# A change to a kernel

A Trainium2 kernel in Tile. Each change is traced through the code before it is run; then its result is given, and at the end why.

## The inputs

From the reference program:

~~~python
kernel_name = 'mk_conv_seq_d2_conv_nchw64_a23f2e'
~~~

The reference program's inputs, by name, type and shape:

~~~text
x: float32 [16, 64, 128, 128]
L0_conv_w1: float32 [64, 64, 20, 20]
L1_conv_gn1_w: float32 [64]
L1_conv_gn1_b: float32 [64]
L1_conv_afno_w1: float32 [2, 4, 16, 16]
L1_conv_afno_b1: float32 [2, 4, 16]
L1_conv_afno_w2: float32 [2, 4, 16, 16]
L1_conv_afno_b2: float32 [2, 4, 16]
L1_conv_gn2_w: float32 [64]
L1_conv_gn2_b: float32 [64]
L1_conv_fe_w: float32 [64, 64]
L1_conv_fe_b: float32 [64]
L1_conv_g1_w: float32 [128, 64]
L1_conv_g1_b: float32 [128]
L1_conv_bn1_g: float32 [128]
L1_conv_bn1_b: float32 [128]
L1_conv_bn1_rm: float32 [128]
L1_conv_bn1_rv: float32 [128]
L1_conv_ca_w1: float32 [8, 128]
L1_conv_ca_b1: float32 [8]
L1_conv_ca_w2: float32 [128, 8]
L1_conv_ca_b2: float32 [128]
L1_conv_g2_w: float32 [64, 128]
L1_conv_g2_b: float32 [64]
L1_conv_bn2_g: float32 [64]
L1_conv_bn2_b: float32 [64]
L1_conv_bn2_rm: float32 [64]
L1_conv_bn2_rv: float32 [64]
L1_conv_g3_w: float32 [16, 64]
L1_conv_g3_b: float32 [16]
L1_conv_shared_w: float32 [2, 64, 64]
L1_conv_shared_b: float32 [2, 64]
L1_conv_expert_w: float32 [16, 64, 64]
L1_conv_expert_b: float32 [16, 64]
~~~

## The kernel

This version passes the check below. Parts that the changes do not touch are left out, as marked.

~~~python
import math
from collections import deque
from contextlib import ExitStack
import numpy as np
import concourse.bass as bass
import concourse.tile as tile
from concourse import mybir
from concourse._compat import with_exitstack
F32 = mybir.dt.float32
AF = mybir.ActivationFunctionType
ALU = mybir.AluOpType
AX = mybir.AxisListType
PSUM = bass.MemoryType.PSUM
DRAM = bass.MemoryType.DRAM
NB, C, N = 16, 64, 128
K = 20
NM = K * K
CH = 100
MD = 32
W1 = 64
NE, TOPK = 16, 4
EPS = 1e-5
HR, KC = 52, 105
KU = KC + 2
CL = C // 2
NSL = 8
(V_FEB, V_GN2W, V_GN2B, V_G1B, V_BN1G, V_BN1B, V_BN1M, V_BN1V, V_CAB1, V_CAB2, V_G2B, V_BN2G,
 V_BN2B, V_BN2M, V_BN2V) = range(15)
V_B1, V_SHB, V_EXB = 15, 17, 19
V_N = V_EXB + NE
def blur_matrix(n):
    x = np.arange(-4, 5, dtype=np.float32)
    k = np.exp(np.float32(-0.5) * x ** 2)
    k = (k / k.sum()).astype(np.float64)
    m = np.zeros((n, n))
    for i in range(n):
        for t in range(9):
            m[i, min(max(i + t - 4, 0), n - 1)] += k[t]
    return m
def constant_tables():
    th = 2 * np.pi / N
    n, k20, m32 = np.arange(N), np.arange(K), np.arange(MD)
    mask = (np.abs(np.fft.fftfreq(N)) <= 0.25).astype(np.float64)
    blur = blur_matrix(N)
    ang = th * np.outer(n, k20)
    fwd1 = np.zeros((N, W1))
    fwd1[:, :2 * K] = np.stack([np.cos(ang), np.sin(ang)], -1).reshape(N, 2 * K)
    fwd2 = np.zeros((N, K, 2, W1))
    for k1 in range(K):
        ph = ang + th * (k1 + k20)[None, :]
        fwd2[:, k1, 0, :K] = 0.5 * (np.cos(ang) - np.sin(ph))
        fwd2[:, k1, 1, :K] = 0.5 * (-np.sin(ang) - np.cos(ph))
    fwd2[..., K:2 * K] = fwd2[..., (-k20) % K]
    e = np.exp(1j * th * np.outer(n, np.arange(K + 1)))
    e1, e2 = blur @ e, mask[:, None] * (blur @ e)
    a32 = th * np.outer(m32, n)
    inv1, inv2 = np.zeros((128, 2, N)), np.zeros((KU, N))
    for r in (0, 64):
        inv1[r:r + 32, 0], inv1[r + 32:r + 64, 0] = np.cos(a32), -np.sin(a32)
        inv1[r:r + 21, 1], inv1[r + 32:r + 52, 1] = e1.real.T, -e1.imag.T[1:]
    cj = np.where(m32 == 0, 1.0, 2.0)[:, None] / N
    inv2[:32], inv2[32:64] = cj * np.cos(a32), -cj * np.sin(a32)
    inv2[64:85], inv2[85:105] = e2.real.T, -e2.imag.T[1:]
    inv2[KC], inv2[KC + 1] = inv2[:32].sum(0), inv2[32:64].sum(0)
    c, s = np.cos(a32).sum(0), np.sin(a32).sum(0)
    bias = np.array([[c, s], [-s, c]])
    by_half = lambda t: t.reshape(-1, 2, 2, N // 2).transpose(0, 1, 3, 2).reshape(-1, 2 * N)
    inv1, bias = by_half(inv1), by_half(bias)
    fm = np.exp(-1j * th * np.outer(m32, n))
    p1, q1, p2, q2 = fm @ e1, fm @ e1.conj(), fm @ e2, fm @ e2.conj()
    spec = np.zeros((K, K, MD, MD), complex)
    f1 = np.concatenate([e1.real, e1.imag[:, 1:]], 1)
    f2 = np.concatenate([e2.real, e2.imag[:, 1:], np.ones((N, 1))], 1)
    r1, r2 = np.linalg.qr(f1, mode="r"), np.linalg.qr(f2, mode="r")
    m1, m2 = e1.mean(0), e2.mean(0)
    mean, dev = np.zeros((K, K)), np.zeros((41 * 42, K, K))
    for k2 in range(K):
        for k1 in range(K):
            spec[k2, k1] = 0.5 * (
                np.outer(p1[:, k1], p2[:, k2]) + np.outer(q1[:, k1], q2[:, k2])
                + 1j * np.outer(p1[:, k1 + 1], p2[:, k2 + 1])
                - 1j * np.outer(q1[:, k1 + 1], q2[:, k2 + 1])
            )
            mean[k2, k1] = (m1[k1] * m2[k2] + 1j * m1[k1 + 1] * m2[k2 + 1]).real
            z = np.zeros((41, 42))
            z[k1, k2] += 1
            if k1 and k2:
                z[20 + k1, 20 + k2] -= 1
            z[k1 + 1, 21 + k2] -= 1
            z[21 + k1, k2 + 1] -= 1
            z[0, 41] -= mean[k2, k1]
            dev[:, k2, k1] = (r1 @ z @ r2.T).ravel()
    k2s = np.argsort(k20 % 2, kind="stable")
    spec = spec[k2s].swapaxes(2, 3).reshape(NM, MD * MD) / N
    spec = np.stack([spec.real, spec.imag], 1)
    mean, dev = mean[k2s], dev[:, k2s]
    dev = np.triu(np.linalg.qr(dev.reshape(41 * 42, NM), mode="r")) / N
    def chunked(a):
        a = a.reshape(4, CH, -1)
        return a.transpose(1, 0, 2)
    sel = np.zeros((CH, 5, 32))
    for loc in range(5):
        sel[loc * K + k20, loc, k20] = 1
    half = np.arange(128) % 64
    grp = (half[:, None] // 8 == half[None, :] // 8) / 16.0
    e_, f_ = np.meshgrid(np.arange(NE), np.arange(NE), indexing="ij")
    pick = np.concatenate([f_ < e_, f_ == e_, np.broadcast_to(np.arange(TOPK), (NE, TOPK)),
                           64 * np.arange(NE)[:, None]], 1)
    out = {
        "fwd1": fwd1,
        "fwd2": fwd2.reshape(N, 2 * K * W1),
        "inv1": inv1,
        "inv2": inv2,
        "bias": bias,
        "spec": chunked(spec.reshape(NM, 2 * MD * MD)),
        "dev": chunked(dev.T.copy()),
        "mean": chunked(np.repeat(mean.reshape(NM, 1), C, 1)),
        "blurc": np.concatenate([blur_matrix(C).T * 2.0 ** -14] * 2),
        "sel": sel.reshape(CH, 5 * 32),
        "grp": grp,
        "pick": pick,
        "half": half[:, None],
        "ident": half[:, None] == np.arange(C)[None, :],
    }
    return {k: np.ascontiguousarray(v, dtype=np.float32) for k, v in out.items()}
@with_exitstack
def hartley_afno_moe_kernel(ctx: ExitStack, tc: tile.TileContext, a: dict, out: bass.AP):
    nc = tc.nc
    P = 128
    const = ctx.enter_context(tc.tile_pool(name="const", bufs=1))
    dram = ctx.enter_context(tc.tile_pool(name="dram", bufs=1, space=DRAM))
    def load(pool, name, shape, eng=None):
        t = pool.tile(shape, F32, name=name + "_sb", tag=name)
        src = a[name]
        if len(shape) == 3 and len(src.shape) == 2:
            src = src.rearrange("p (a b) -> p a b", b=shape[2])
        (eng or nc.sync).dma_start(t, src)
        return t
    on_modes = ExitStack()
    otp = on_modes.enter_context(tc.tile_pool(name="ot", bufs=1, side="right"))
    ot = otp.tile([CH, 4, NB * C], F32, name="ot")
    od = dram.tile([NB, K, C, K], F32, name="od")
    ond = dram.tile([NB, K, C, K], F32, name="ond")
    gs1 = const.tile([P, 2, NB], F32, name="gs1")
    o1d = dram.tile([NB, 2, C, MD * MD], F32, name="o1d")
    exd = dram.tile([NE, C, C + 1], F32, name="exd")
    with tc.tile_pool(name="modes", bufs=1) as mp:
        x2 = mp.tile([P, 2, NB, NM], F32, name="x2")
        wk = mp.tile([P, K // 2 + 1, K, C], F32, name="wk")
        gb = blur_matrix(NB)
        with tc.tile_pool(name="f_x", bufs=10) as xp, tc.tile_pool(name="f_t", bufs=2) as tp, \
                tc.tile_pool(name="f_c", bufs=1) as fc, \
                tc.tile_pool(name="f_p1", bufs=4, space=PSUM) as pp1, \
                tc.tile_pool(name="f_p2", bufs=2, space=PSUM) as pp2:
            fwd1 = load(fc, "fwd1", [P, W1], nc.gpsimd)
            fwd2 = None
            wn = fc.tile([P, K, C], F32, name="wn")
            seen = set()
            def along_columns(b, t1):
                ps = pp2.tile([P, K // 2, W1], F32, name="ps2")
                for m in range(K // 2):
                    for t in range(2):
                        for h in range(2):
                            j = 2 * (2 * m + h) + t
                            nc.tensor.matmul(ps[h * C:(h + 1) * C, m, :], lhsT=t1[:, j, :],
                                             rhs=fwd2[:, j, :], start=(t == 0), stop=(t == 1))
                pn = tp.tile([P, K // 2, K], F32, name="pn")
                nc.scalar.copy(pn, ps[:, :, K:2 * K])
                xm = tp.tile([P, K, K], F32, name="xm")
                for half, op in ((0, ALU.add), (1, ALU.subtract)):
                    to = xm[half * C:(half + 1) * C]
                    nc.vector.tensor_tensor(to[:, 0:1], ps[0:C, 0:1, 0:K], pn[0:C, 0:1], op)
                    nc.vector.tensor_tensor(to[:, 2:K:2], ps[0:C, 1:, 0:K],
                                            pn[0:C, K // 2 - 1:0:-1], op)
                    nc.vector.tensor_tensor(to[:, 1:K:2], ps[C:P, :, 0:K],
                                            pn[C:P, ::-1], op)
                xf = xm.rearrange("p a b -> p (a b)")
                for bo in range(NB):
                    g = float(gb[bo, b])
                    if g == 0.0:
                        continue
                    to = x2[:, 0, bo, :]
                    if bo in seen:
                        nc.vector.scalar_tensor_tensor(to, xf, g, to, ALU.mult, ALU.add)
                    else:
                        nc.vector.tensor_scalar(to, xf, g, None, ALU.mult)
                        seen.add(bo)
                    if not gb[bo, b + 1:].any():
                        nc.scalar.mul(x2[0:C, 1, bo], x2[C:P, 0, bo], -1.0)
                        nc.scalar.copy(x2[C:P, 1, bo], x2[0:C, 0, bo])
            behind = None
            for b in range(NB):
                t1 = tp.tile([P, 2 * K, C], F32, name="t1")
                for c0 in range(0, C, 8):
                    xt = xp.tile([P, 8, N], F32, name="xt")
                    nc.sync.dma_start(xt, a["x"][b, :, c0:c0 + 8])
                    ps = pp1.tile([P, 8, W1], F32, name="ps1")
                    for i in range(8):
                        for h in range(2):
                            cols = slice(h * 64, (h + 1) * 64)
                            nc.tensor.matmul(ps[cols, i, :], lhsT=xt[:, i, cols],
                                             rhs=fwd1, start=True, stop=True)
                    src = ps[:, :, 0:2 * K].rearrange("p c j -> p j c")
                    nc.scalar.copy(t1[:, :, c0:c0 + 8], src)
                    if c0 == 8 and behind:
                        along_columns(*behind)
                behind = (b, t1)
                fwd2 = fwd2 or load(fc, "fwd2", [P, 2 * K, W1])
                if 0 < b <= K // 2 + 1:
                    k = b - 1
                    nc.scalar.copy(wk[C:P, k, 0], wn[C:P, 0])
                    nc.scalar.copy(wk[C:P, k, 1:K], wn[C:P, K - 1:0:-1])
                if b <= K // 2:
                    nc.sync.dma_start(wk[0:C, b], a["w"][b])
                    nc.sync.dma_start(wn[C:P], a["w"][(-b) % K])
            along_columns(*behind)
        sc = on_modes.enter_context(tc.tile_pool(name="s_c", bufs=1, side="right"))
        blurc = load(sc, "blurc", [P, C])
        dev = load(sc, "dev", [CH, 4, NM])
        mean = load(sc, "mean", [CH, 4, C])
        gn1 = load(sc, "gn1", [P, 2, C])
        ident = load(sc, "ident", [P, C])
        sel = load(sc, "sel", [CH, 5, 32])
        w1 = load(sc, "w1", [P, 2, P])
        vec = load(const, "vec", [P, V_N])
        spec = load(sc, "spec", [CH, 4, 2 * MD * MD])
        exw = load(sc, "exw", [P, C, NE])
        with tc.tile_pool(name="m_o", bufs=1) as op, \
                tc.tile_pool(name="m_p", bufs=2, space=PSUM) as pp, \
                tc.tile_pool(name="m_p2", bufs=4, space=PSUM) as pp2:
            om = [op.tile([P, NB, NM // 2], F32, name=f"om{h}") for h in range(2)]
            lok, upk = (t[h * C:(h + 1) * C].rearrange("o b (k2 k1) -> o k1 k2 b", k1=K)
                        for h, t in enumerate(om))
            for k1 in range(K // 2 + 1):
                ps = pp.tile([P, K // 2, 2, NB, 2], F32, name="psm")
                for m in range(K // 2):
                    k = k1 * K + 2 * m
                    for h in range(2):
                        nc.tensor.matmul(ps[h * C:(h + 1) * C, m].rearrange("p a b q -> p (a b q)"),
                                         lhsT=wk[:, k1, 2 * m + h, :], rhs=x2[:, :, :, k:k + 2],
                                         start=True, stop=True)
                lo, up = ps[0:C, :, :, :, 0], ps[C:P, :, :, :, 1]
                nc.scalar.copy(lok[:, k1], lo[:, :, 0])
                nc.vector.tensor_copy(upk[:, k1], up[:, :, 0])
                if k1 % (K // 2):
                    nc.scalar.copy(lok[:, K - k1, 0:1], lo[:, 0:1, 1])
                    nc.scalar.copy(lok[:, K - k1, K // 2 - 1:0:-1], lo[:, 1:, 1])
                    nc.vector.tensor_copy(upk[:, K - k1, ::-1], up[:, :, 1])
            for b0 in range(0, NB, 8):
                for cc in range(2):
                    pq = [pp2.tile([CH, 8, C], F32, name="pst") for h in range(2)]
                    for i in range(8):
                        for h, (m0, m1) in ((0, (0, C)), (1, (C, CH)), (1, (0, C)), (0, (C, CH))):
                            g = slice(h * C, (h + 1) * C)
                            nc.tensor.matmul(pq[h][m0:m1, i, :],
                                             lhsT=om[h][g, b0 + i, cc * CH + m0:cc * CH + m1],
                                             rhs=blurc[g], start=True, stop=True)
                    for h in range(2):
                        dst = ot[:, 2 * h + cc, b0 * C:(b0 + 8) * C]
                        src = pq[h].rearrange("p b c -> p (b c)")
                        if h:
                            nc.scalar.copy(dst, src)
                        else:
                            nc.vector.tensor_copy(dst, src)
    s3 = ctx.enter_context(ExitStack())
    pool = lambda name, bufs, **kw: s3.enter_context(tc.tile_pool(name=name, bufs=bufs, **kw))
    kp, smp, sp = pool("k", 1), pool("small", 2), pool("spc", 2)
    v2 = load(kp, "v2", [P, 2, C])
    v2a = kp.tile([P, 2, 2, CL], F32, name="v2a")
    v2b = kp.tile([P, 2, 2, CL], F32, name="v2b")
    b2 = kp.tile([2, C], F32, name="b2t")
    for ri in range(2):
        nc.sync.dma_start(b2[ri:ri + 1], a["b2"][32 * ri:32 * ri + 1, 0:C])
    bias = load(kp, "bias", [2, 2, N])
    b2r = kp.tile([P, 2, C], F32, name="b2r")
    b2x = dram.tile([2, N, C], F32, name="b2x")
    inv1 = load(kp, "inv1", [P, 2, N])
    inv2 = load(kp, "inv2", [KU, N])
    grp = load(kp, "grp", [P, P])
    few = load(kp, "few", [P, P])
    fe2 = kp.tile([P, C], F32, name="fe2")
    shw = kp.tile([P, 2, C], F32, name="shw2")
    shd = a["shw"].rearrange("p (k o) -> p k o", k=2)
    for hf in range(2):
        rows = slice(hf * C, (hf + 1) * C)
        nc.sync.dma_start(fe2[rows], a["few"][rows, rows])
        nc.sync.dma_start(shw[rows], shd[rows, :, rows])
    g1w = load(kp, "g1w", [P, P])
    ca1 = load(kp, "ca1", [P, 8])
    ca2 = load(kp, "ca2", [8, P])
    g2w = load(kp, "g2w", [P, C])
    g3w = load(kp, "g3w", [C, NE])
    g3b = load(kp, "g3b", [P, NE])
    pick = load(kp, "pick", [NE, 2 * NE + TOPK + 1])
    half_at = load(kp, "half", [P, 1])
    ones_e = kp.tile([NE, P], F32, name="ones_e")
    nc.vector.memset(ones_e, 1.0)
    bm = kp.tile([P, CL, KC], F32, name="bm")
    nc.gpsimd.memset(bm, 0.0)
    mhalf = const.tile([P, 1], F32, name="mhalf")
    nc.vector.memset(mhalf, -0.5)
    root_e = kp.tile([P, TOPK], F32, name="root_e")
    nc.vector.memset(root_e, math.exp(0.5))
    col = lambda i, p=P: vec[0:p, i:i + 1]
    with tc.tile_pool(name="s_w", bufs=2) as sw, tc.tile_pool(name="s_o", bufs=1) as so, \
            tc.tile_pool(name="s_p1", bufs=3, space=PSUM) as pp1, \
            tc.tile_pool(name="s_p2", bufs=2, space=PSUM) as pp2, \
            tc.tile_pool(name="s_p3", bufs=2, space=PSUM) as pp3:
        ones = sc.tile([P, C], F32, name="ones")
        nc.vector.memset(ones, 1.0)
        ext = sc.tile([C, NE, C + 1], F32, name="ext")
        nc.gpsimd.tensor_copy(ext[:, :, 0:C], exw[0:C].rearrange("p o e -> p e o"))
        nc.gpsimd.tensor_copy(ext[:, :, C], vec[0:C, V_EXB:V_EXB + NE])
        nc.gpsimd.dma_start(exd.rearrange("e i o -> i e o"), ext)
        HB, HG = NB // 2, NB // 2 * 8
        QB = NB // 4
        st = sc.tile([P, QB * C], F32, name="st")
        ok = so.tile([P, QB, C, K], F32, name="ok")
        onk = so.tile([P, QB, C, K], F32, name="onk")
        nc.gpsimd.memset(onk, 0.0)
        psm = pp1.tile([P, 512], F32, name="psd")
        halves = [(slice(h * C, (h + 1) * C), slice(h * 512, (h + 1) * 512)) for h in range(2)]
        for kc in range(4):
            for g, cols in halves:
                nc.tensor.matmul(psm[g], lhsT=mean[:, kc, :], rhs=ot[:, kc, cols],
                                 start=(kc == 0), stop=(kc == 3))
        sqs = []
        for g, cols in halves:
            sq = sw.tile([CH, 4, 512], F32, name="sq")
            sqs.append(sq)
            for rc in range(4):
                ps = pp2.tile([P, 512], F32, name="psx")
                for kc in range(rc, 4):
                    nc.tensor.matmul(ps[:CH], lhsT=dev[:, kc, rc * CH:(rc + 1) * CH],
                                     rhs=ot[:, kc, cols], start=(kc == rc), stop=(kc == 3))
                nc.scalar.activation(sq[:, rc], ps[:CH], AF.Square)
        psv = pp1.tile([P, 512], F32, name="psd")
        for rc in range(4):
            for (g, cols), sq in zip(halves, sqs):
                nc.tensor.matmul(psv[g], lhsT=ones[:CH], rhs=sq[:, rc], start=(rc == 0), stop=(rc == 3))
        wc = sc.tile([P, 2, C], F32, name="wc")
        nc.scalar.copy(wc[0:C, 0], w1[0:C, 0, 0:C])
        nc.scalar.copy(wc[0:C, 1], w1[0:C, 1, 0:C])
        nc.scalar.mul(wc[C:P, 0], w1[C:P, 1, C:P], -1.0)
        nc.scalar.copy(wc[C:P, 1], w1[C:P, 0, C:P])
        b1 = sc.tile([P, 1], F32, name="b1")
        for ri in range(2):
            nc.scalar.copy(b1[ri * C:(ri + 1) * C], vec[ri * C:(ri + 1) * C, V_B1 + ri:V_B1 + ri + 1])
        grouped = lambda t: t.rearrange("p (g i) -> p g i", i=8)
        over = lambda t: t.unsqueeze(2).to_broadcast([P, HG, 8])
        small = lambda n, *shape: sc.tile([P, *shape], F32, name=n)
# ... lines 352 to 380 left out
        nc.vector.tensor_tensor(own_s[:, 1], own_s[:, 0], mc, ALU.mult)
        nc.vector.tensor_scalar(own_s[:, 1], own_s[:, 1], -1.0, gc[:, 1:2], ALU.mult, ALU.add)
        for h, (g, _) in enumerate(halves):
            for g2, _ in halves:
                nc.vector.tensor_copy(gs1[g2, :, h * HB:(h + 1) * HB], own_s[g])
        s1 = small("s1", HB, 8, 8)
        nc.vector.tensor_tensor(s1, by_b(y).unsqueeze(3).to_broadcast([P, HB, 8, 8]),
                                grouped(gn1[:, 0]).unsqueeze(1).to_broadcast([P, HB, 8, 8]), ALU.mult)
        s1 = s1.rearrange("p b g i -> p (b g i)")
        for q in range(4):
            g = slice(q * 32, (q + 1) * 32)
            i = q % 2 * QB * C
            nc.vector.tensor_scalar(st[g], s1[g, i:i + QB * C], 1.0, None, ALU.add)
        def modes(m):
            ps = pp1.tile([P, 2, QB * C], F32, name="psd")
            for i in range(2):
                ch, loc = divmod(i * K // 2 + m, 5)
                for q in range(4):
                    nc.tensor.matmul(ps[q * 32:(q + 1) * 32, i], lhsT=sel[:, loc, :],
                                     rhs=ot[:, ch, q * QB * C:(q + 1) * QB * C],
                                     start=True, stop=True)
            nc.vector.tensor_tensor(
                ok[:, :, :, 2 * m:2 * m + 2].rearrange("p b c k -> p k (b c)"), ps,
                st.unsqueeze(1).to_broadcast([P, 2, QB * C]), ALU.mult)
        def modes_out(i):
            nc.scalar.mul(onk[:, i, :, 0:K - 1], ok[:, i, :, 1:K], -1.0)
            for q in range(4):
                nc.gpsimd.dma_start(od[q * QB + i], ok[q * 32:q * 32 + K, i])
                nc.gpsimd.dma_start(ond[q * QB + i], onk[q * 32 + 1:q * 32 + 1 + K, i])
        def layer(b, n, xk, o1):
            cols = slice(n * 512, (n + 1) * 512)
            ps = pp3.tile([P, 512], F32, name="pso")
            for ri in range(2):
                nc.tensor.matmul(ps[ri * C:(ri + 1) * C], lhsT=wc[:, ri], rhs=xk[:, cols],
                                 start=True, stop=True)
            nc.scalar.activation(o1[:, cols], ps, AF.Gelu, bias=b1)
            if n:
                nc.sync.dma_start(o1d[b].rearrange("r c k -> (r c) k"), o1)
        def prepare():
            for hf in range(2):
                cs = slice(hf * CL, (hf + 1) * CL)
                nc.scalar.copy(v2a[0:C, hf], v2[0:C, :, cs])
                nc.scalar.mul(v2a[C:P, hf, 0], v2[C:P, 0, cs], -1.0)
                nc.scalar.copy(v2a[C:P, hf, 1], v2[C:P, 1, cs])
                nc.scalar.copy(v2b[:, hf, 0], v2[:, 1, cs])
                nc.scalar.mul(v2b[0:C, hf, 1], v2[0:C, 0, cs], -1.0)
                nc.scalar.copy(v2b[C:P, hf, 1], v2[C:P, 0, cs])
            ps = pp3.tile([P, 512], F32, name="pso")
            for i in range(2):
                nc.tensor.matmul(ps[:, i * C:(i + 1) * C], lhsT=bias[:, i], rhs=b2, start=True, stop=True)
            nc.scalar.copy(b2r.rearrange("p i c -> p (i c)"), ps[:, 0:2 * C])
            nc.sync.dma_start(b2x.rearrange("i n c -> n i c"), b2r)
            def folded(rows, i_b, i_g, i_b2, i_m, i_v, extra, tag):
                sc_ = kp.tile([P, 1], F32, name="bns" + tag)
                sf_ = kp.tile([P, 1], F32, name="bnf" + tag)
                s_, f_ = sc_[0:rows], sf_[0:rows]
                nc.vector.tensor_scalar(s_, col(i_v, rows), EPS, None, ALU.add)
                nc.gpsimd.tensor_tensor(s_, s_, mhalf[0:rows, 0:1], ALU.pow)
                nc.vector.tensor_tensor(s_, s_, col(i_g, rows), ALU.mult)
                nc.vector.tensor_tensor(f_, col(i_b, rows), col(i_m, rows), ALU.subtract)
                nc.vector.tensor_tensor(f_, f_, s_, ALU.mult)
                nc.vector.tensor_tensor(f_, f_, col(i_b2, rows), ALU.add)
                nc.vector.tensor_scalar(s_, s_, extra, None, ALU.mult)
                return s_, f_
# ... lines 445 to 448 left out
        for b in range(NB):
            xk = sw.tile([P, MD * MD], F32, name="xk")
            o1 = sw.tile([P, MD * MD], F32, name="o1")
            for n in range(2):
                cols = slice(n * 512, (n + 1) * 512)
                ps = pp2.tile([P, 512], F32, name="psx")
                for kc in range(4):
                    for ri in range(2):
                        nc.tensor.matmul(
                            ps[ri * C:(ri + 1) * C], lhsT=ot[:, kc, b * C:(b + 1) * C],
                            rhs=spec[:, kc, ri * 1024 + n * 512:ri * 1024 + (n + 1) * 512],
                            start=(kc == 0), stop=(kc == 3))
                nc.vector.tensor_scalar(xk[:, cols], ps, gs1[:, 0, b:b + 1], None, ALU.mult)
                if n == 0:
                    nc.vector.scalar_tensor_tensor(xk[0:C, 0:1], gs1[0:C, 1, b:b + 1], float(N),
                                                   xk[0:C, 0:1], ALU.mult, ALU.add)
                if behind:
                    layer(*behind)
# ... lines 467 to 473 left out
        layer(*behind)
    on_modes.close()
    with s3:
        up_, hpp, fp, gp, selp = (pool(n, q) for n, q in (
            ("u", 1), ("hp", 14), ("feats", 9), ("g", 7), ("selw", 2)))
        ps1 = pool("ps1", 2, space=PSUM)
        ps2 = pool("ps2", 3, space=PSUM)
        u = up_.tile([P, N, C], F32, name="u")
        nc.sync.dma_start(u[KC:KU], b2x)
        behind_a, behind_d = deque(), deque()
        def on_act(f):
            behind_a.append(f)
        def on_dve(f):
            behind_d.append(f)
            while len(behind_d) > 1:
                behind_d.popleft()()
        def done(left=1):
            while len(behind_a) > left:
                behind_a.popleft()()
        def flush():
            done(0)
            while behind_d:
                behind_d.popleft()()
        def spectrum(box):
            b = box["b"]
            s = box["s"] = sp.tile([P, MD * MD], F32, name="s")
            nc.sync.dma_start(s, o1d[b].rearrange("r c k -> (r c) k"))
            for h in range(2):
                r, i = (0, 32) if h else (64, 96)
                cs = slice(h * CL, (h + 1) * CL)
                for at, q, src in ((r, 0, od), (i, 1, od), (r + 1, 21, od), (i, 21, ond)):
                    nc.sync.dma_start(bm[at:at + K, :, 64 + q:64 + q + K], src[b, :, cs, :])
        def spectrum_f(box, q):
            ps = ps2.tile([P, 16, 2, CL], F32, name="pe")
            for i in range(16):
                j = q * 16 + i
                for h in range(2):
                    for ri, w in enumerate((v2a, v2b)):
                        p0 = h * C + ri * MD
                        nc.tensor.matmul(ps[p0:p0 + MD, i].rearrange("p r c -> p (r c)"),
                                         lhsT=box["s"][:, j * MD:(j + 1) * MD],
                                         rhs=w[:, h].rearrange("p r c -> p (r c)"),
                                         start=True, stop=True)
            def evacuate():
                bmf = bm[:, :, 0:64].rearrange("p c (r j) -> p r c j", r=2)
                nc.scalar.copy(bmf[:, :, :, q * 16:(q + 1) * 16], ps.rearrange("p i r c -> p r c i"))
                if q:
                    box["spectrum"] = True
            on_act(evacuate)
        def rows(box, q):
            if q == 0:
                if "spectrum" not in box:
                    flush()
            ps = ps2.tile([P, 2, 4, N], F32, name="pe")
            for i in range(4):
                for part, h in ((0, 0), (1, 0), (0, 1), (1, 1)):
                    k0 = C * (h ^ part)
                    rs = slice(k0, k0 + (HR if part else C))
                    cs = slice(64, KC) if part else slice(0, 64)
                    nc.tensor.matmul(ps[cs, h, i, :], lhsT=bm[rs, 4 * q + i, cs],
                                     rhs=inv1[rs, part], start=True, stop=True)
            def evacuate():
                dst = u[0:KC].rearrange("p n (h s) -> p h s n", h=2)[:, :, 4 * q:4 * q + 4, :]
                nc.scalar.copy(dst.rearrange("p h s n -> p n h s"),
                               ps[0:KC].rearrange("p h s n -> p n h s"))
                box["rows"] = q + 1
            on_act(evacuate)
        def pixels(box, t):
            if t == 0:
                if box["rows"] < 8:
                    flush()
                box["stats"] = smp.tile([P, 2 * NSL, 6], F32, name="stats")
                box["h"] = []
            ps = ps2.tile([P, 2, 512], F32, name="pe")
            for r in range(8):
                row = t * 8 + r
                nc.tensor.matmul(
                    ps[:, r // 4, r % 4 * N:(r % 4 + 1) * N],
                    lhsT=u[0:KU, 2 * row:2 * row + 2, :].rearrange("p h c -> p (h c)"),
                    rhs=inv2, start=True, stop=True)
            def evacuate():
                h = hpp.tile([P, 2, 512], F32, name="h")
                box["h"].append(h)
                nc.scalar.activation(h, ps, AF.Identity, bias=gs1[:, 1, box["b"]:box["b"] + 1])
                def statistics():
                    for p in range(2):
                        nc.vector.bn_stats(box["stats"][:, 2 * t + p, :], h[:, p])
                    if t == NSL - 1:
                        box["mv"] = smp.tile([P, 2], F32, name="mv")
                        nc.vector.bn_aggr(box["mv"], box["stats"])
                on_dve(statistics)
            on_act(evacuate)
        def norm2(box):
# ... lines 567 to 569 left out
            gmp = ps1.tile([P, 16], F32, name="pa")
            nc.tensor.matmul(gmp[:, 0:1], lhsT=grp, rhs=mv[:, 0:1], start=True, stop=True)
            w = smp.tile([P, 5], F32, name="n2")
            m, d, q, s, t = (w[:, i:i + 1] for i in range(5))
            nc.vector.tensor_copy(m, gmp[:, 0:1])
            nc.vector.tensor_tensor(d, mv[:, 0:1], m, ALU.subtract)
            nc.vector.scalar_tensor_tensor(q, d, d, mv[:, 1:2], ALU.mult, ALU.add)
            yield
            gvp = ps1.tile([P, 16], F32, name="pa")
            nc.tensor.matmul(gvp[:, 0:1], lhsT=grp, rhs=q, start=True, stop=True)
            nc.vector.tensor_scalar(s, gvp[:, 0:1], EPS, None, ALU.add)
            nc.gpsimd.tensor_tensor(s, s, mhalf[:, 0:1], ALU.pow)
            nc.vector.tensor_tensor(s, s, col(V_GN2W), ALU.mult)
# ... lines 583 to 585 left out
            fs = smp.tile([P, C], F32, name="fs")
            nc.vector.tensor_scalar(fs, fe2, s, None, ALU.mult)
            fbp = ps1.tile([P, 16], F32, name="pa")
            nc.tensor.matmul(fbp[:, 0:1], lhsT=few, rhs=t, start=True, stop=True)
            fb = smp.tile([P, 1], F32, name="fb")
            nc.scalar.activation(fb, fbp[:, 0:1], AF.Identity, bias=col(V_FEB))
            box["fs"], box["fb"] = fs, fb
            yield
        def feature(box, t):
            if t == 0:
                box["f"], box["sums"] = [], smp.tile([P, NSL], F32, name="sums")
            if len(box["h"]) <= t:
                flush()
            f = fp.tile([P, 2, 512], F32, name="f")
            box["f"].append(f)
            ps = ps2.tile([P, 2, 512], F32, name="pe")
            for half, p in ((0, 0), (1, 1), (0, 1), (1, 0)):
                rows_ = slice(half * C, (half + 1) * C)
                nc.tensor.matmul(ps[p * C:(p + 1) * C, half], lhsT=box["fs"][rows_],
                                 rhs=box["h"][t][rows_, p], start=True, stop=True)
            def activate():
                nc.scalar.activation(f, ps, AF.Gelu, bias=box["fb"],
                                     accum_out=box["sums"][:, t:t + 1])
                box["features"] = t + 1
            on_act(activate)
        def gate(box):
            if box["features"] < NSL:
                flush()
            gs = smp.tile([P, 1], F32, name="gs")
            nc.vector.tensor_reduce(gs, box["sums"], AX.X, ALU.add)
            z = ps1.tile([P, 16], F32, name="pa")
            nc.tensor.matmul(z[:, 0:1], lhsT=g1w, rhs=gs, start=True, stop=True)
            h1 = smp.tile([P, 1], F32, name="h1")
            nc.scalar.activation(h1, z[:, 0:1], AF.Gelu, bias=bn1f, scale=bn1s)
            yield
            z = ps1.tile([P, 16], F32, name="pa")
            nc.tensor.matmul(z[0:8, 0:1], lhsT=ca1, rhs=h1, start=True, stop=True)
            c1 = smp.tile([8, 1], F32, name="c1")
            nc.scalar.activation(c1, z[0:8, 0:1], AF.Gelu, bias=col(V_CAB1, 8))
            yield
            z = ps1.tile([P, 16], F32, name="pa")
            nc.tensor.matmul(z[:, 0:1], lhsT=ca2, rhs=c1, start=True, stop=True)
            th = smp.tile([P, 1], F32, name="th")
            nc.scalar.activation(th, z[:, 0:1], AF.Tanh, bias=col(V_CAB2))
            hs = smp.tile([P, 1], F32, name="hs")
            nc.vector.scalar_tensor_tensor(hs, th, 1.0, h1, ALU.add, ALU.mult)
            yield
            z = ps1.tile([P, 16], F32, name="pa")
            nc.tensor.matmul(z[0:C, 0:1], lhsT=g2w, rhs=hs, start=True, stop=True)
            h2 = smp.tile([C, NE], F32, name="h2")
            nc.scalar.activation(h2, z[0:C, 0:1].to_broadcast([C, NE]), AF.Gelu, bias=bn2f, scale=bn2s)
            yield
            z = ps1.tile([P, 16], F32, name="pa")
            nc.tensor.matmul(z[0:NE], lhsT=h2, rhs=g3w, start=True, stop=True)
            sco = smp.tile([NE, NE], F32, name="sco")
            nc.vector.tensor_tensor(sco, z[0:NE], g3b[0:NE], ALU.add)
            yield
            own = smp.tile([NE, 1], F32, name="own")
            tmp = smp.tile([NE, NE], F32, name="tmp")
# ... lines 645 to 648 left out
            rank = smp.tile([NE, 1], F32, name="rank")
            nc.vector.tensor_reduce(rank, tmp, AX.X, ALU.add)
            oh = smp.tile([NE, 2, TOPK], F32, name="oh")
# ... lines 652 to 655 left out
            z = ps1.tile([P, 16], F32, name="pa")
            nc.tensor.matmul(z[:, 0:2 * TOPK], lhsT=ones_e, rhs=oh.rearrange("p i k -> p (i k)"),
                             start=True, stop=True)
            wt = smp.tile([P, TOPK], F32, name="wt")
            nc.vector.tensor_copy(wt, z[:, 0:TOPK])
            dv = smp.tile([P, TOPK], F32, name="dv")
            nc.vector.tensor_scalar(dv, wt, wt[:, 0:1], None, ALU.subtract)
            nc.gpsimd.tensor_tensor(dv, root_e, dv, ALU.pow)
            ati = smp.tile([P, TOPK], mybir.dt.int32, name="ati")
            nc.vector.tensor_scalar(ati, z[:, TOPK:2 * TOPK], half_at, None, ALU.add)
            box["wl"] = []
            for k in range(TOPK):
                wl = selp.tile([P, C + 1], F32, name=f"wl{k}")
# ... lines 669 to 673 left out
            den = smp.tile([P, 1], F32, name="den")
            nc.vector.tensor_reduce(den, dv, AX.X, ALU.add)
            nc.vector.reciprocal(den, den)
            wt2 = smp.tile([P, TOPK], F32, name="wt2")
# ... lines 678 to 680 left out
        def expert(box, t, w, bias, share, then=None):
# ... lines 682 to 684 left out
            ps = ps2.tile([P, 2, 512], F32, name="pe")
# ... lines 686 to 689 left out
            def activate():
                g = gp.tile([P, 2, 512], F32, name="g")
                nc.scalar.activation(g, ps, AF.Gelu, bias=bias)
                def add():
                    nc.vector.scalar_tensor_tensor(h, g, share(), h, ALU.mult, ALU.add)
                    if then:
                        then()
                on_dve(add)
            on_act(activate)
        def store(box, t):
            for half in range(2):
                r0 = half * 64 + t * 8
                nc.sync.dma_start(out[box["b"], :, r0:r0 + 8, :].rearrange("c n m -> c (n m)"),
                                  box["h"][t][half * C:(half + 1) * C].rearrange("c p m -> c (p m)"))
        GROUPS = [(t, k) for shared, nk in ((True, 2), (False, TOPK)) for t0 in range(0, NSL, 2)
                  for k in (range(-nk, 0) if shared else range(nk)) for t in (t0, t0 + 1)]
        NG = len(GROUPS)
        def group(box, n):
            t, k = GROUPS[n]
            if k < 0:
                expert(box, t, shw[:, k + 2], col(V_SHB + k + 2), lambda: 0.5)
            else:
                w = box["wl"][k]
                expert(box, t, w[:, 0:C], w[:, C:C + 1], lambda: box["wt"][:, k:k + 1],
                       (lambda: store(box, t)) if k == TOPK - 1 else None)
        def step(name, make):
            def f(box, i):
                if i == 0:
                    box[name] = make(box)
                next(box[name], None)
            return f
        PIECES = (
# ... lines 722 to 741 left out
    def diagonal(blocks):
        n = sum(len(b) for b in blocks)
        m, at = np.zeros((n, n), f32), 0
        for b in blocks:
            m[at:at + len(b), at:at + len(b)] = b
            at += len(b)
        return m
    twice = lambda v: np.concatenate([v, v])
    w1, v2 = ([diagonal(w[j]) for j in range(2)] for w in (p["afno_w1"], p["afno_w2"]))
    b1, b2 = p["afno_b1"].reshape(2, C), p["afno_b2"].reshape(2, C)
    vec = np.zeros((128, V_N), f32)
    for at, v in (
        (V_B1, twice(b1[0])), (V_B1 + 1, twice(b1[1])), (V_FEB, twice(p["fe_b"])), (V_GN2W, twice(p["gn2_w"])),
        (V_GN2B, twice(p["gn2_b"])), (V_G1B, p["g1_b"]), (V_BN1G, p["bn1_g"]), (V_BN1B, p["bn1_b"]),
        (V_BN1M, p["bn1_rm"]), (V_BN1V, p["bn1_rv"]), (V_CAB1, p["ca_b1"]), (V_CAB2, p["ca_b2"]),
        (V_G2B, p["g2_b"]), (V_BN2G, p["bn2_g"]), (V_BN2B, p["bn2_b"]), (V_BN2M, p["bn2_rm"]),
        (V_BN2V, p["bn2_rv"]), (V_SHB, twice(p["shared_b"][0])), (V_SHB + 1, twice(p["shared_b"][1])),
# ... lines 759 to 762 left out
    both = np.stack([b2[0], b2[1]]), np.stack([b2[1], b2[0]])
    exw = p["expert_w"].transpose(2, 1, 0)
# ... lines 765 to 782 left out
def kernel(**inputs):
# ... lines 784 to 787 left out
    for name, v in (laid_out(inputs) | constant_tables()).items():
# ... lines 789 to 792 left out
        args[name] = nc.dram_tensor(f"in_{name}_dram", v.shape, mybir.dt.from_np(v.dtype),
                                    kind="ExternalInput").ap()
    out = nc.dram_tensor("out_0_dram", (NB, C, N, N), F32, kind="ExternalOutput").ap()
# ... lines 796 to 800 left out
~~~

## The check

Each version is built for the chip and then run in the instruction-level simulator with its race detector on. The run must end, and the outputs must be finite and agree with the reference within bounds. A version can fail by a data race, a semaphore race, a deadlock, NaN or inf, wrong values, a read of memory that it has not written, or a refusal by the build. The simulator fills memory that was never written with NaN and refuses most reads of bytes that still belong to an earlier tile. Tile gives a tile its slot at its first write; tiles of one tag take their slots in the order in which the code first writes them, while other ready work may be reordered; a deadlock over slots is found when the kernel is built. The race detector takes semaphore waits and drains, with what follows from them, as order. Queue order serves between TensorE's matmuls and transposes, except in the row-tile case below; on another engine it does not order a compute instruction's write after an earlier compute instruction's read, whatever the distance. It also counts as data races, when nothing orders them, two engines on one PSUM bank and 32-partition quadrant, reads included; two matmuls from different row tiles of one tiling mode into one bank and quadrant; and two Pool instructions in which different Q7 cores both read or both write the same 16 partitions, the cores being counted from each operand's start partition. A wait on an engine's compute instruction covers its earlier compute instructions. Most reads of SBUF or PSUM bytes last written under another tensor's name are refused, padding included.

## Change 1, to the kernel above

~~~diff
--- before.py
+++ after.py
@@ -21,7 +21,7 @@
 NE, TOPK = 16, 4
 EPS = 1e-5
 HR, KC = 52, 105
-KU = KC + 2
+MH = 33
 CL = C // 2
 NSL = 8
 (V_FEB, V_GN2W, V_GN2B, V_G1B, V_BN1G, V_BN1B, V_BN1M, V_BN1V, V_CAB1, V_CAB2, V_G2B, V_BN2G,
@@ -54,18 +54,17 @@
     e = np.exp(1j * th * np.outer(n, np.arange(K + 1)))
     e1, e2 = blur @ e, mask[:, None] * (blur @ e)
     a32 = th * np.outer(m32, n)
-    inv1, inv2 = np.zeros((128, 2, N)), np.zeros((KU, N))
+    inv1, inv2 = np.zeros((128, 2, N)), np.zeros((KC, N))
     for r in (0, 64):
         inv1[r:r + 32, 0], inv1[r + 32:r + 64, 0] = np.cos(a32), -np.sin(a32)
         inv1[r:r + 21, 1], inv1[r + 32:r + 52, 1] = e1.real.T, -e1.imag.T[1:]
     cj = np.where(m32 == 0, 1.0, 2.0)[:, None] / N
     inv2[:32], inv2[32:64] = cj * np.cos(a32), -cj * np.sin(a32)
     inv2[64:85], inv2[85:105] = e2.real.T, -e2.imag.T[1:]
-    inv2[KC], inv2[KC + 1] = inv2[:32].sum(0), inv2[32:64].sum(0)
-    c, s = np.cos(a32).sum(0), np.sin(a32).sum(0)
-    bias = np.array([[c, s], [-s, c]])
-    by_half = lambda t: t.reshape(-1, 2, 2, N // 2).transpose(0, 1, 3, 2).reshape(-1, 2 * N)
-    inv1, bias = by_half(inv1), by_half(bias)
+    kept = np.concatenate([np.arange(MH), np.arange(N - MH, N)])
+    inv2 = np.concatenate([inv2[:64], np.pad(inv2[64:, kept], ((0, 64 - KC + 64), (0, 0)))], 1)
+    inv2 = np.concatenate([inv2, inv2])
+    inv1 = inv1.reshape(128, 2, 2, 8, 2, 4).transpose(0, 1, 4, 3, 5, 2).reshape(128, 2 * N)
     fm = np.exp(-1j * th * np.outer(m32, n))
     p1, q1, p2, q2 = fm @ e1, fm @ e1.conj(), fm @ e2, fm @ e2.conj()
     spec = np.zeros((K, K, MD, MD), complex)
@@ -111,7 +110,6 @@
         "fwd2": fwd2.reshape(N, 2 * K * W1),
         "inv1": inv1,
         "inv2": inv2,
-        "bias": bias,
         "spec": chunked(spec.reshape(NM, 2 * MD * MD)),
         "dev": chunked(dev.T.copy()),
         "mean": chunked(np.repeat(mean.reshape(NM, 1), C, 1)),
@@ -187,7 +185,7 @@
                         seen.add(bo)
                     if not gb[bo, b + 1:].any():
                         nc.scalar.mul(x2[0:C, 1, bo], x2[C:P, 0, bo], -1.0)
-                        nc.scalar.copy(x2[C:P, 1, bo], x2[0:C, 0, bo])
+                        nc.vector.tensor_copy(x2[C:P, 1, bo], x2[0:C, 0, bo])
             behind = None
             for b in range(NB):
                 t1 = tp.tile([P, 2 * K, C], F32, name="t1")
@@ -223,8 +221,6 @@
         sel = load(sc, "sel", [CH, 5, 32])
         w1 = load(sc, "w1", [P, 2, P])
         vec = load(const, "vec", [P, V_N])
-        spec = load(sc, "spec", [CH, 4, 2 * MD * MD])
-        exw = load(sc, "exw", [P, C, NE])
         with tc.tile_pool(name="m_o", bufs=1) as op, \
                 tc.tile_pool(name="m_p", bufs=2, space=PSUM) as pp, \
                 tc.tile_pool(name="m_p2", bufs=4, space=PSUM) as pp2:
@@ -240,12 +236,13 @@
                                          lhsT=wk[:, k1, 2 * m + h, :], rhs=x2[:, :, :, k:k + 2],
                                          start=True, stop=True)
                 lo, up = ps[0:C, :, :, :, 0], ps[C:P, :, :, :, 1]
-                nc.scalar.copy(lok[:, k1], lo[:, :, 0])
-                nc.vector.tensor_copy(upk[:, k1], up[:, :, 0])
+                copy = nc.vector.tensor_copy if k1 % 2 else nc.scalar.copy
+                copy(lok[:, k1], lo[:, :, 0])
+                copy(upk[:, k1], up[:, :, 0])
                 if k1 % (K // 2):
-                    nc.scalar.copy(lok[:, K - k1, 0:1], lo[:, 0:1, 1])
-                    nc.scalar.copy(lok[:, K - k1, K // 2 - 1:0:-1], lo[:, 1:, 1])
-                    nc.vector.tensor_copy(upk[:, K - k1, ::-1], up[:, :, 1])
+                    copy(lok[:, K - k1, 0:1], lo[:, 0:1, 1])
+                    copy(lok[:, K - k1, K // 2 - 1:0:-1], lo[:, 1:, 1])
+                    copy(upk[:, K - k1, ::-1], up[:, :, 1])
             for b0 in range(0, NB, 8):
                 for cc in range(2):
                     pq = [pp2.tile([CH, 8, C], F32, name="pst") for h in range(2)]
@@ -262,20 +259,21 @@
                             nc.scalar.copy(dst, src)
                         else:
                             nc.vector.tensor_copy(dst, src)
+    sc2 = on_modes.enter_context(tc.tile_pool(name="s_c2", bufs=1, side="right"))
+    spec = load(sc2, "spec", [CH, 4, 2 * MD * MD])
+    exw = load(sc2, "exw", [P, C, NE])
     s3 = ctx.enter_context(ExitStack())
     pool = lambda name, bufs, **kw: s3.enter_context(tc.tile_pool(name=name, bufs=bufs, **kw))
     kp, smp, sp = pool("k", 1), pool("small", 2), pool("spc", 2)
     v2 = load(kp, "v2", [P, 2, C])
     v2a = kp.tile([P, 2, 2, CL], F32, name="v2a")
     v2b = kp.tile([P, 2, 2, CL], F32, name="v2b")
-    b2 = kp.tile([2, C], F32, name="b2t")
-    for ri in range(2):
-        nc.sync.dma_start(b2[ri:ri + 1], a["b2"][32 * ri:32 * ri + 1, 0:C])
-    bias = load(kp, "bias", [2, 2, N])
-    b2r = kp.tile([P, 2, C], F32, name="b2r")
-    b2x = dram.tile([2, N, C], F32, name="b2x")
+    b2 = kp.tile([P, 2, CL], F32, name="b2t")
+    b2d = a["b2"].rearrange("p (r c) -> p r c", r=2)
+    for hf in range(2):
+        nc.sync.dma_start(b2[hf * C:(hf + 1) * C], b2d[:, :, hf * CL:(hf + 1) * CL])
     inv1 = load(kp, "inv1", [P, 2, N])
-    inv2 = load(kp, "inv2", [KU, N])
+    inv2 = load(kp, "inv2", [P, N + 2 * MH])
     grp = load(kp, "grp", [P, P])
     few = load(kp, "few", [P, P])
     fe2 = kp.tile([P, C], F32, name="fe2")
@@ -295,7 +293,7 @@
     half_at = load(kp, "half", [P, 1])
     ones_e = kp.tile([NE, P], F32, name="ones_e")
     nc.vector.memset(ones_e, 1.0)
-    bm = kp.tile([P, CL, KC], F32, name="bm")
+    bm = kp.tile([P, CL, 2 * C], F32, name="bm")
     nc.gpsimd.memset(bm, 0.0)
     mhalf = const.tile([P, 1], F32, name="mhalf")
     nc.vector.memset(mhalf, -0.5)
@@ -425,11 +423,8 @@
                 nc.scalar.copy(v2b[:, hf, 0], v2[:, 1, cs])
                 nc.scalar.mul(v2b[0:C, hf, 1], v2[0:C, 0, cs], -1.0)
                 nc.scalar.copy(v2b[C:P, hf, 1], v2[C:P, 0, cs])
-            ps = pp3.tile([P, 512], F32, name="pso")
-            for i in range(2):
-                nc.tensor.matmul(ps[:, i * C:(i + 1) * C], lhsT=bias[:, i], rhs=b2, start=True, stop=True)
-            nc.scalar.copy(b2r.rearrange("p i c -> p (i c)"), ps[:, 0:2 * C])
-            nc.sync.dma_start(b2x.rearrange("i n c -> n i c"), b2r)
+            for r0 in (32, 96):
+                nc.scalar.mul(b2[r0:r0 + 32, 1], b2[r0:r0 + 32, 1], -1.0)
             def folded(rows, i_b, i_g, i_b2, i_m, i_v, extra, tag):
                 sc_ = kp.tile([P, 1], F32, name="bns" + tag)
                 sf_ = kp.tile([P, 1], F32, name="bnf" + tag)
@@ -479,7 +474,6 @@
         ps1 = pool("ps1", 2, space=PSUM)
         ps2 = pool("ps2", 3, space=PSUM)
         u = up_.tile([P, N, C], F32, name="u")
-        nc.sync.dma_start(u[KC:KU], b2x)
         behind_a, behind_d = deque(), deque()
         def on_act(f):
             behind_a.append(f)
@@ -516,7 +510,11 @@
                                          start=True, stop=True)
             def evacuate():
                 bmf = bm[:, :, 0:64].rearrange("p c (r j) -> p r c j", r=2)
-                nc.scalar.copy(bmf[:, :, :, q * 16:(q + 1) * 16], ps.rearrange("p i r c -> p r c i"))
+                for i in (0, 8):
+                    j = q * 16 + i
+                    nc.vector.tensor_tensor(bmf[:, :, :, j:j + 8],
+                                            ps[:, i:i + 8].rearrange("p i r c -> p r c i"),
+                                            b2.unsqueeze(3).to_broadcast([P, 2, CL, 8]), ALU.add)
                 if q:
                     box["spectrum"] = True
             on_act(evacuate)
@@ -524,18 +522,19 @@
             if q == 0:
                 if "spectrum" not in box:
                     flush()
-            ps = ps2.tile([P, 2, 4, N], F32, name="pe")
+            ps = ps2.tile([P, 2, 4, 2, C], F32, name="pe")
             for i in range(4):
-                for part, h in ((0, 0), (1, 0), (0, 1), (1, 1)):
-                    k0 = C * (h ^ part)
-                    rs = slice(k0, k0 + (HR if part else C))
-                    cs = slice(64, KC) if part else slice(0, 64)
-                    nc.tensor.matmul(ps[cs, h, i, :], lhsT=bm[rs, 4 * q + i, cs],
-                                     rhs=inv1[rs, part], start=True, stop=True)
+                for part in range(2):
+                    for h, p in ((0, 0), (1, 1), (1, 0), (0, 1)):
+                        k0 = C * (h ^ part)
+                        rs = slice(k0, k0 + (HR if part else C))
+                        nc.tensor.matmul(ps[p * C:(p + 1) * C, h, i, part, :],
+                                         lhsT=bm[rs, 4 * q + i, part * C:(part + 1) * C],
+                                         rhs=inv1[rs, part, p * C:(p + 1) * C], start=True, stop=True)
             def evacuate():
-                dst = u[0:KC].rearrange("p n (h s) -> p h s n", h=2)[:, :, 4 * q:4 * q + 4, :]
+                dst = u.rearrange("p n (h s) -> p h s n", h=2)[:, :, 4 * q:4 * q + 4, :]
                 nc.scalar.copy(dst.rearrange("p h s n -> p n h s"),
-                               ps[0:KC].rearrange("p h s n -> p n h s"))
+                               ps.rearrange("p h s a n -> p (a n) h s"))
                 box["rows"] = q + 1
             on_act(evacuate)
         def pixels(box, t):
@@ -545,12 +544,20 @@
                 box["stats"] = smp.tile([P, 2 * NSL, 6], F32, name="stats")
                 box["h"] = []
             ps = ps2.tile([P, 2, 512], F32, name="pe")
-            for r in range(8):
-                row = t * 8 + r
-                nc.tensor.matmul(
-                    ps[:, r // 4, r % 4 * N:(r % 4 + 1) * N],
-                    lhsT=u[0:KU, 2 * row:2 * row + 2, :].rearrange("p h c -> p (h c)"),
-                    rhs=inv2, start=True, stop=True)
+            quadrants = ((0, 0), (1, 1), (0, 1), (1, 0))
+            for r in range(4):
+                n = 2 * (4 * t + r)
+                for p, half in quadrants:
+                    k = slice(p * C, (p + 1) * C)
+                    nc.tensor.matmul(ps[half * C:(half + 1) * C, p, r * N:(r + 1) * N],
+                                     lhsT=u[k, n + half, :], rhs=inv2[k, 0:N], start=True, stop=False)
+                for p, half in quadrants:
+                    k = slice(p * C, (p + 1) * C)
+                    to = ps[half * C:(half + 1) * C, p, r * N:(r + 1) * N]
+                    nc.tensor.matmul(bass.AP(to.tensor, to.offset, [to.ap[0], (N - MH, 2), (1, MH)]),
+                                     lhsT=u[k, C + n + half, :],
+                                     rhs=inv2[k, N:].rearrange("k (a n) -> k a n", a=2),
+                                     start=False, stop=True)
             def evacuate():
                 h = hpp.tile([P, 2, 512], F32, name="h")
                 box["h"].append(h)
~~~

### Trace

1. The hunks, in order.
- `KU` goes; `MH = 33` arrives.
- `inv2` becomes [128, 194]; `inv1` columns are reordered; the `bias` table goes.
- One `x2` copy moves from ScalarE to VectorE.
- `spec` and `exw` move to a new right-side pool `s_c2`, opened after `modes` closes.
- The `psm` evacuations use one engine per `k1`.
- `b2` becomes [128, 2, 32]; `b2r`, `b2x` go; `inv2` is loaded as [P, 194].
- `bm` grows to [P, 32, 128].
- `prepare` negates `b2[32:64, 1]` and `b2[96:128, 1]`.
- The DMA into `u[KC:KU]` goes.
- `spectrum_f` evacuates on VectorE and adds `b2`.
- `rows` uses ps [P, 2, 4, 2, 64] and fills all of `u`.
- `pixels` uses 64×64 tiles, with `start=True, stop=False` then `start=False` groups.

2. PSUM flags in `pixels`. Does a `start=True` clear the bits of an open group? The Trainium skill, page "PSUM — Partial Sum Buffer", states that a first matmul clears the written-bits of its whole 2 KiB bank on the quadrants it writes. ps is [P, 2, 512] fp32, so bank = p and partitions = half. The four `quadrants` give four distinct (bank, partition pair) regions. At r=0 the starts write columns 0:128 of each region, and the four accumulates follow. At r=1 the start clears the bits over the finished columns 0:128, whose data stays, and writes 128:256. At r=3 the columns are 384:512. Matmuls run in program order, so each region has one open group at a time and the adds land on set bits.

3. Row tiles in `pixels`. Row tile p reads `u[k]` and `inv2[k]` at partitions 64p and writes bank p only, in both loops. No bank receives two row tiles.

4. Row tiles in `rows`. ps holds 2·4·2·64 = 1024 fp32, and h has stride 512, so bank = h. The row tile is `k0 = C * (h ^ part)`. At i=0, part=0, the pair (h=0, p=0) uses row tile 0 and writes bank 0, partitions 0:64, columns 0:64. At part=1 the pair (h=0, p=0) has k0=64, so row tile 64 writes bank 0, partitions 0:64, columns 64:128. Two row tiles now reach the same bank and the same quadrants 0 and 1.

In the earlier version part 0 wrote partitions 0:64 and part 1 wrote 64:105. Each bank and quadrant therefore saw one row tile only: bank 0 lower from tile 0, bank 0 upper from tile 64, bank 1 lower from tile 64, bank 1 upper from tile 0. The change removes that separation.

5. Are the two matmuls in one tiling mode? Part 0 has K=64 and M=64. Part 1 has K=HR=52 and M=64. Tiles come in 32-row strips, so 52 rows occupy a 64-row tile, and both are 64×64. Is there anything that orders them? Both sit on the TensorE queue with three matmuls between them and no wait written. Tile gives two TensorE instructions queue order only. The check states that queue order does not serve across row tiles and counts such a pair as a race. The PSUM page reports error 1004 for this case at four or more fp32 columns; here there are 64. All waits on `bm` or on the ps slot precede both matmuls and place no order between them. The same pair recurs for (1,1), (1,0), (0,1), for every i, and between part 1 of i and part 0 of i+1. This is a PSUM bank conflict at the first `rows` call, q=0, b=0.

6. Does anything fail earlier, at the build? The hand-built output pattern is `[to.ap[0], (N - MH, 2), (1, MH)]`: columns 0:33 and 95:128 of the row, 66 elements, inside the 128 columns and the bank. `rhs` is `inv2[k, 128:194]` as [64, 2, 33], also 66. `kept` lists 0..32 and 95..127; the mask keeps |f| ≤ 0.25, that is 0..32 and 96..127, and column 95 adds zero. The pad is 64−105+64 = 23, and 41+23 = 64 rows. The doubled table is [128, 194], matching the load. The `inv1` reshape has 128·2·2·8·2·4 = 128·256 elements. No shape disagrees.

7. The VectorE add in `spectrum_f`. One input is PSUM, one is SBUF, all start at partition 0, and each has three free dims [2, 32, 8]. Trips: q=0 gives j=0, 8; q=1 gives j=16, 24, ending at 32 per r. VectorE is the sole reader of that ps. `b2` is written whole by the two DMAs, 64 partitions each, which needs `a["b2"]` to be [64, 128]; `laid_out` is partly left out, and `both` with the old reads at rows 0 and 32, columns 0:C, fits that shape without proving it. The in-place negations start at partitions 32 and 96 and are tracked by Tile.

8. Written bytes of `bm` and `u`. The `memset` covers all 128 columns of `bm`, so columns 105:128 read by part 1 are zeros. Rows 0:52 and 64:116 lie within the tile. In `rows` every (p, h, i, part) cell of ps is written, so the full read is defined. `(a n)` merges, since a has stride 64 and n counts 64. The destination covers all 128 partitions, `u` columns 4q..4q+3 and 32+4q.. for q=0..7, so dropping the `u[KC:KU]` DMA leaves no hole.

9. Row mapping. The old axes of `inv1` are (half, t, p, r4), n = 64·half + 8t + 4p + r4. The new order is (p, t, r4, half), so tile p holds index 8t + 2·r4 + half. `pixels` reads `n + half` with n = 2(4t + r), which agrees, and writes bank p, slot r, as `store` expects for row 8t + 4p + r.

10. The early hunks. The `x2` copy reads `x2[0:C, 0, bo]` after VectorE's own write; Tile tracks it, it has one SBUF input, and the passing code already shifts partitions on VectorE in the `gs1` copies. With one engine per `k1`, each `psm` tile has a single reader, and ScalarE now reads `up` at partition 64, which is legal. Moving `spec` (32 KiB) and `exw` (4 KiB) to `s_c2` lowers the peak during `modes`; afterwards the total matches the earlier one. `s_c2` closes first on the `on_modes` stack, in order. `bm` grows by 32·23·4 = 2944 bytes and `inv2` by 264, while `bias` (1024) and `b2r` (512) go; the net growth is under 2 KiB, and the full total cannot be formed from the printed lines. PSUM tag `pe` stays at two banks.

11. Weighing. The bank conflict of steps 4 and 5 is certain on every schedule, once `rows` first runs. A build refusal, for space or for the hand-built pattern, would come first but is only possible and has no printed line behind it. The values trace correctly where checked. The forecast is a data race between row tiles 0 and 64 on one PSUM bank and quadrant in `rows`.

Verdict before the run: it fails with a data race (chance of passing: 10 in 100).

### Result

The version failed with a data race.

~~~text
PsumBankConflict: PSUM bank conflict (core 0): PE WRITE(pe_5183) and the earlier PE WRITE(pe_5183) both use PSUM bank 4, partitions 0-31, and nothing orders them: the earlier instruction is PE instruction #3601 and engine PE is only synchronized with PE instructions through #3600. PSUM collision: two Tensor Engine matmuls from different row tiles (stationary operands at SBUF partitions 0 and 64, tiling mode 64x64) write the same PSUM bank quadrant (partitions 0-63 and 0-63) without ordering. The PE array runs different row tiles of one tiling mode concurrently; on trn2 this is NRT error 1004 (PSUM_COLLISION) at 4 or more fp32 columns per matmul and silently wrong sums at 1-2 columns.
Prior Instruction I-5184 :  PE Matmult wait:S[DVE_49]>=375 out=[dt.float32@pe_5183_set:[[1024, 64], [1, 64]]] in=[dt.float32@inv1_sb_4156_set:[[256, 64], [1, 64]], dt.float32@bm_4188_set:[[4096, 64], [1, 64]]] start_tensor_calc=True stop_tensor_calc=True tile_size=(64, 64) tile_position=(0, 0) 
Current Instruction I-5188 :  PE Matmult wait:S[DMAHW1_49]>=400 out=[dt.float32@pe_5183_set+64:[[1024, 64], [1, 64]]] in=[dt.float32@inv1_sb_4156_set+16512:[[256, 52], [1, 64]], dt.float32@bm_4188_set+262208:[[4096, 52], [1, 64]]] start_tensor_calc=True stop_tensor_calc=True tile_size=(64, 64) tile_position=(64, 0) 
~~~

## Trying a fix

Steps 4 and 5 found this: I-5184 and I-5188 are their parts 0 and 1 of h=0, p=0, i=0, in `pe_5183`, bank 4. Repair: one row tile per bank. `inv1` repeats at 0 and 64, so `spectrum` can store part 1 of half h at 64h.

~~~diff
--- before.py
+++ after.py
@@ -494,5 +494,5 @@
             nc.sync.dma_start(s, o1d[b].rearrange("r c k -> (r c) k"))
             for h in range(2):
-                r, i = (0, 32) if h else (64, 96)
+                r, i = (64, 96) if h else (0, 32)
                 cs = slice(h * CL, (h + 1) * CL)
                 for at, q, src in ((r, 0, od), (i, 1, od), (r + 1, 21, od), (i, 21, ond)):
@@ -527,5 +527,5 @@
                 for part in range(2):
                     for h, p in ((0, 0), (1, 1), (1, 0), (0, 1)):
-                        k0 = C * (h ^ part)
+                        k0 = C * h
                         rs = slice(k0, k0 + (HR if part else C))
                         nc.tensor.matmul(ps[p * C:(p + 1) * C, h, i, part, :],
~~~

Bank h now receives only row tile 64h, for both parts and both p, so queue order suffices. The DMAs and the matmuls move together, columns 64:105 stay apart from the spectrum's columns 0:64, and no space total changes. `pixels` and `feature` already keep one row tile per bank. The remaining risk is wrong values in the unreached `pixels` accumulation or in tables resting on left-out lines; the traced indices agree, so a pass is likely. Chance of passing: 87 in 100.

The patched version passed the check.

The patch cures the fault: with the operands and the `spectrum` DMAs tied to h, the part-0 and part-1 writes of each bank share a row tile. No wait is added and the change's layout stays. The run confirms the check passes; the patched version was not run on a chip, and no hunk was tested alone. The forecast's "tables resting on left-out lines" can mean `a["b2"]`, whose final layout is set in left-out lines of `laid_out`; `inv1` and `inv2` are printed whole.

## Why change 1 failed

The Trainium skill, page "PSUM — Partial Sum Buffer", gives the rule: different row tiles of one tiling mode may not write one bank and quadrant unsynchronised. The kernel before the change had the same `k0` line, but `ps[cs, h, i, :]` sent part 0 to partitions 0:64 and part 1 to 64:105, one row tile per bank and quadrant. With 64 columns per matmul, a chip would raise error 1004 where the two overlap (not run).

The trace in hindsight. Steps 4 and 5 decided it, naming the pair the message reports. Step 5 is false in "All waits on `bm` or on the ps slot precede both matmuls": I-5188 carries its own `wait:S[DMAHW1_49]>=400`, though that wait leaves the pair unordered. `tile_size=(64, 64)` confirms that 52 rows take a 64-row tile. The `bm` offsets fit q=0, i=0; b=0 is likely. Step 7 rested on the left-out `laid_out` for the shape of `a["b2"]`. The first run started, which settles the build doubts over space and the hand-built pattern. The patched version keeps `pixels`, the `b2` add and `s_c2` and passes, which settles those together for the simulator; no second fault showed.

To carry over. When a change moves matmul operands to other partitions, or matmul outputs to other partitions or banks of PSUM, list for each bank and 32-partition quadrant the start partitions of the operands of every matmul writing it. Two row tiles of one tiling mode there collide even on disjoint columns unless something orders them.
